# Moving the router-centring products from the query-feature bank in the first group to a free PSUM bank in the set-up phase, with the matching vector-engine copies and the clearing of `resid`

A Trainium2 kernel in raw Bass, reviewed for correctness before it was run.

## The reference

~~~python
import numpy as np
import jax
import jax.numpy as jnp
def _softmax(x, axis=-1):
    return jax.nn.softmax(x, axis=axis)
def _gelu(x):
    return jax.nn.gelu(x, approximate=True)
def _silu(x):
    return jax.nn.silu(x)
def _sigmoid(x):
    return jax.nn.sigmoid(x)
def _layernorm(x, axis=-1, eps=1e-05):
    m = jnp.mean(x, axis=axis, keepdims=True)
    v = jnp.var(x, axis=axis, keepdims=True)
    return (x - m) / jnp.sqrt(v + eps)
def _scatter_add(tgt, idx, src, axis=0):
    return tgt.at[idx].add(src)
def _segment_sum(src, seg, n):
    return jax.ops.segment_sum(src, seg, n)
kernel_name = 'mk_lm_tower_d1_tok_ids1024_r4_c0cdb6'
def setup_inputs(seed: int=0):
    np.random.seed(seed)
    _w = jnp.asarray
    def _rec_inputs():
        import jax
        import jax.numpy as jnp
        _rk = jax.random.key(seed)
        x = jax.random.randint(jax.random.fold_in(_rk, 1), (4, 1024), 0, 12564, jnp.int32)
        return x
    x = _rec_inputs()
    def _L0_tok_setup():
        import jax, jax.numpy as jnp
        import numpy as np
        VOCAB = 50257
        D_MODEL = 256
        N_BASES = 4
        B, S = (8, 2048)
        key = jax.random.key(seed)
        k1, k2, k3, k4 = jax.random.split(key, 4)
        x = jax.random.randint(k1, (B, S), 0, VOCAB, dtype=jnp.int32).astype(jnp.int64)
        coeff_weight = jax.random.normal(k2, (VOCAB, N_BASES), dtype=jnp.float32)
        base_embed_weight = jax.random.normal(k3, (N_BASES, D_MODEL), dtype=jnp.float32)
        lang_bias = jax.random.normal(k4, (N_BASES, D_MODEL), dtype=jnp.float32)
        return {'x': x, 'lang_id': 2, 'coeff_weight': coeff_weight, 'base_embed_weight': base_embed_weight, 'lang_bias': lang_bias}
    _L0_tok_all = _L0_tok_setup()
    _L0_tok_in = {k: v for k, v in _L0_tok_all.items() if k in ('coeff_weight', 'base_embed_weight', 'lang_bias')}
    del _L0_tok_all
    def _L0_attn_setup():
        import jax, jax.numpy as jnp
        import numpy as np
        import math
        B, S, D, H = (4, 512, 256, 16)
        DK = D // H
        key = jax.random.key(seed)
        ks = jax.random.split(key, 5)
        scale = 1.0 / math.sqrt(D)
        return {'x': jax.random.normal(ks[0], (B, S, D), dtype=jnp.float32), 'Wv': jax.random.normal(ks[1], (D, D), dtype=jnp.float32) * scale, 'bv': jax.random.normal(ks[2], (D,), dtype=jnp.float32) * scale, 'Wo': jax.random.normal(ks[3], (D, D), dtype=jnp.float32) * scale, 'bo': jax.random.normal(ks[4], (D,), dtype=jnp.float32) * scale}
    _L0_attn_all = _L0_attn_setup()
    _L0_attn_in = {k: v for k, v in _L0_attn_all.items() if k in ('Wv', 'bv', 'Wo', 'bo')}
    del _L0_attn_all
    def _L0_ffn_setup():
        import jax, jax.numpy as jnp
        import numpy as np
        NUM_EXPERTS = 8
        TOP_K = 2
        MOE_DIM = 512
        def _moe_forward(x, moe_router, moe_w13, moe_w2):
            b, s, d = x.shape
            x_flat = x.reshape(b * s, d)
            router_logits = jnp.einsum('td,de->te', x_flat, moe_router)
            topk_logits, topk_idx = jax.lax.top_k(router_logits, TOP_K)
            topk_weights = jax.nn.softmax(topk_logits, axis=-1).astype(x.dtype)
            tokens = x_flat.shape[0]
            expert_ids = topk_idx.reshape(tokens * TOP_K)
            dispatch_weights = topk_weights.reshape(tokens * TOP_K)
            sort_idx = jnp.argsort(expert_ids, axis=0)
            token_ids = jnp.arange(tokens * TOP_K, dtype=jnp.int32) // TOP_K
            token_ids_sort = token_ids[sort_idx]
            x_sort = x_flat[token_ids_sort]
            w_sort = dispatch_weights[sort_idx].astype(x_flat.dtype)
            group_sizes = jnp.bincount(expert_ids, length=NUM_EXPERTS).astype(jnp.int32)
            w13_out = jax.lax.ragged_dot(x_sort, moe_w13, group_sizes)
            gate, up = jnp.split(w13_out, [MOE_DIM], axis=-1)
            hidden = jax.nn.silu(gate) * up
            out_dispatch = jax.lax.ragged_dot(hidden, moe_w2, group_sizes)
            out_flat = jnp.zeros_like(x_flat).at[token_ids_sort].add(out_dispatch * w_sort[:, None], mode='drop')
            return out_flat.reshape(b, s, d)
        key = jax.random.key(seed)
        k1, k2, k3, k4 = jax.random.split(key, 4)
        B, S, D = (4, 512, 256)
        x = jax.random.normal(k1, (B, S, D), dtype=jnp.float32)
        moe_router = jax.random.normal(k2, (D, NUM_EXPERTS), dtype=jnp.float32) * 0.02
        moe_w13 = jax.random.normal(k3, (NUM_EXPERTS, D, 2 * MOE_DIM), dtype=jnp.float32) * 0.02
        moe_w2 = jax.random.normal(k4, (NUM_EXPERTS, MOE_DIM, D), dtype=jnp.float32) * 0.02
        return {'x': x, 'moe_router': moe_router, 'moe_w13': moe_w13, 'moe_w2': moe_w2}
    _L0_ffn_all = _L0_ffn_setup()
    _L0_ffn_in = {k: v for k, v in _L0_ffn_all.items() if k in ('moe_router', 'moe_w13', 'moe_w2')}
    del _L0_ffn_all
    return {'x': x, 'L0_tok_coeff_weight': _L0_tok_in['coeff_weight'], 'L0_tok_base_embed_weight': _L0_tok_in['base_embed_weight'], 'L0_tok_lang_bias': _L0_tok_in['lang_bias'], 'L0_attn_Wv': _L0_attn_in['Wv'], 'L0_attn_bv': _L0_attn_in['bv'], 'L0_attn_Wo': _L0_attn_in['Wo'], 'L0_attn_bo': _L0_attn_in['bo'], 'L0_ffn_moe_router': _L0_ffn_in['moe_router'], 'L0_ffn_moe_w13': _L0_ffn_in['moe_w13'], 'L0_ffn_moe_w2': _L0_ffn_in['moe_w2']}
def reference(x, L0_tok_coeff_weight, L0_tok_base_embed_weight, L0_tok_lang_bias, L0_attn_Wv, L0_attn_bv, L0_attn_Wo, L0_attn_bo, L0_ffn_moe_router, L0_ffn_moe_w13, L0_ffn_moe_w2):
    import jax
    import jax.numpy as jnp
    def _L0_tok_ref(x, lang_id, coeff_weight, base_embed_weight, lang_bias):
        import jax, jax.numpy as jnp
        import numpy as np
        VOCAB = 50257
        D_MODEL = 256
        N_BASES = 4
        B, S = (8, 2048)
        coeff = jax.nn.softmax(coeff_weight[x], axis=-1)
        bases = base_embed_weight + lang_bias
        scale = jnp.sqrt(jnp.asarray(bases.shape[1], dtype=bases.dtype))
        out = jnp.einsum('bsn,nd->bsd', coeff, bases) * scale
        out = out + lang_bias[lang_id] * 0.1
        return out
    def _L0_attn_ref(x, Wv, bv, Wo, bo):
        import jax, jax.numpy as jnp
        import numpy as np
        import math
        B, S, D, H = (4, 512, 256, 16)
        DK = D // H
        b, s, d = x.shape
        h, dk = (H, DK)
        p = jnp.einsum('bsd,ed->bse', x, Wv) + bv
        p = p.reshape(b, s, h, dk).transpose(0, 2, 1, 3)
        q = k = v = p
        scores = jnp.einsum('bhqd,bhkd->bhqk', q, k) / math.sqrt(dk)
        attn = jax.nn.softmax(scores, axis=-1)
        out = jnp.einsum('bhqk,bhkd->bhqd', attn, v)
        out = out.reshape(b, s, h * dk)
        return jnp.einsum('bsd,ed->bse', out, Wo) + bo
    def _L0_ffn_ref(x, moe_router, moe_w13, moe_w2):
        import jax, jax.numpy as jnp
        import numpy as np
        NUM_EXPERTS = 8
        TOP_K = 2
        MOE_DIM = 512
        def _moe_forward(x, moe_router, moe_w13, moe_w2):
            b, s, d = x.shape
            x_flat = x.reshape(b * s, d)
            router_logits = jnp.einsum('td,de->te', x_flat, moe_router)
            topk_logits, topk_idx = jax.lax.top_k(router_logits, TOP_K)
            topk_weights = jax.nn.softmax(topk_logits, axis=-1).astype(x.dtype)
            tokens = x_flat.shape[0]
            expert_ids = topk_idx.reshape(tokens * TOP_K)
            dispatch_weights = topk_weights.reshape(tokens * TOP_K)
            sort_idx = jnp.argsort(expert_ids, axis=0)
            token_ids = jnp.arange(tokens * TOP_K, dtype=jnp.int32) // TOP_K
            token_ids_sort = token_ids[sort_idx]
            x_sort = x_flat[token_ids_sort]
            w_sort = dispatch_weights[sort_idx].astype(x_flat.dtype)
            group_sizes = jnp.bincount(expert_ids, length=NUM_EXPERTS).astype(jnp.int32)
            w13_out = jax.lax.ragged_dot(x_sort, moe_w13, group_sizes)
            gate, up = jnp.split(w13_out, [MOE_DIM], axis=-1)
            hidden = jax.nn.silu(gate) * up
            out_dispatch = jax.lax.ragged_dot(hidden, moe_w2, group_sizes)
            out_flat = jnp.zeros_like(x_flat).at[token_ids_sort].add(out_dispatch * w_sort[:, None], mode='drop')
            return out_flat.reshape(b, s, d)
        return _moe_forward(x, moe_router, moe_w13, moe_w2)
    h = _L0_tok_ref(x, 2, L0_tok_coeff_weight, L0_tok_base_embed_weight, L0_tok_lang_bias)
    h = h + _L0_attn_ref(_layernorm(h, axis=-1), L0_attn_Wv, L0_attn_bv, L0_attn_Wo, L0_attn_bo)
    h = h + _L0_ffn_ref(_layernorm(h, axis=-1), L0_ffn_moe_router, L0_ffn_moe_w13, L0_ffn_moe_w2)
    return h
_drawn_inputs = setup_inputs
def setup_inputs(seed=0):
    import zlib
    import numpy as np
    out = dict(_drawn_inputs(seed))
    spreads = {}
    factors = {'L0_attn_bv': 8.0,
     'L0_attn_bo': 8.0,
     'L0_ffn_moe_router': 8.0,
     'L0_ffn_moe_w13': 8.0,
     'L0_ffn_moe_w2': 8.0}
    for name, (base, spread) in spreads.items():
        noise = np.random.default_rng([zlib.crc32(name.encode()), seed]).standard_normal(out[name].shape)
        drawn = base * np.exp(spread * noise) if base else spread * noise
        out[name] = jnp.asarray(drawn.astype(out[name].dtype))
    for name, factor in factors.items():
        out[name] = (out[name] * factor).astype(out[name].dtype)
    return out
~~~

## The kernel before

This version passed the check below.

Parts that the change does not touch are left out, as marked.

~~~python
import math
from contextlib import ExitStack
import concourse.bass as bass
from concourse import mybir
F32 = mybir.dt.float32
BF16 = mybir.dt.bfloat16
F16 = mybir.dt.float16
I32 = mybir.dt.int32
U32 = mybir.dt.uint32
ALU = mybir.AluOpType
ACT = mybir.ActivationFunctionType
X = mybir.AxisListType.X
ds = bass.ds
P = 128
NBATCH, S, D = 4, 1024, 256
T = NBATCH * S
NT = T // P
KT = S // P
H = 16
DK = D // H
NB = 4
NA = NB + 1
E, FF = 8, 512
PART = 32
NSPLIT = 6
HG = H // 4
XR0 = 64
XC0 = XR0 + NA
XROWS = XC0 + NB
QROWS = XROWS + NA * NA
ONE_PAIR = 0x3F803F80
NJ = D // DK
NR = S // NJ
ETILES = 2 * T // P + E
ECOLS = ETILES + 2
USUAL = ETILES - 4
SAFE = 40.0
XW = D + 2
DE = D + E
SLOTS = T // P
TROWS = 3 * P
FREE = 2
XBUF = 4
WIDE, BUFS, RING = 3, 2, 4
EARLY = 3
GROUPS = NBATCH * HG
GITEMS = 4 * 2 * KT
GQUADS = GITEMS // 4
ITEMS = GROUPS * GITEMS
UNITS = -(-ITEMS // WIDE)
EPS = 1e-5
ROOM = 11000
EXPERTS_ROOM = 7200
TINY = 1e-30
# ... lines 55 to 81 left out
def attention(g, ins, out, sem, tmp, early, late, initial):
    PS, w13, w2 = g.PS, ins["w13"], ins["w2"]
    wo_s = g.shared[:, EARLY * 4 * D + RING * WIDE * 512:].rearrange("p (c d) -> p c d", c=2)
    base_s, lb_s, cst_s = early("base_s", [NB, D]), early("lb_s", [NB, D]), early("cst_s", [NB, D])
    bt, bc, msum = g.bt_ext[:, 0:D], early("bc", [NB, D]), early("msum", [NB, 2])
    wvT_s, bc_bc = early("wvT_s", [P, 2, D]), early("bc_bc", [P, 2, NB, NB])
    m5T, bv_s = early("m5T", [P, 2, NA]), early("bv_s", [P, 2])
# ... lines 89 to 102 left out
    const_ready, gathered = sem("const_ready"), [sem(f"gathered{b}") for b in range(NBATCH)]
    kr_ready, kq_in, kr_copied, kr_saved = sem("kr_ready"), sem("kq_in"), sem("kr_copied"), sem("kr_saved")
    dve_out, pe_step, va_zeroed, xq_set = sem("w_dve_out"), sem("w_pe_step"), sem("va_zeroed"), sem("xq_set")
    submax, exped, xtok_ready, va_ready = sem("submax"), sem("exped"), sem("xtok_ready"), sem("va_ready")
# ... lines 107 to 111 left out
    u1, u2 = tmp("u1", [P, 512], BF16), tmp("u2", [P, 512], BF16)
    ures, rc = tmp("ures", [P, 512]), tmp("rc", [P, 2, E])
    first_rows = tmp.room[:, 0:XBUF * XW]
    assert tmp.at >= XBUF * XW
# ... lines 116 to 121 left out
    z, z_blk = tmp("z", [P, 2, 4, NJ // 2, NB]), tmp("z_blk", [P, 2, 2, P])
    h1s, xn, rows = tmp("h1s", [P, 2, 2, DE]), tmp("xn", [P, 2, D]), tmp("rows", [P, 2, 2, XW], I32)
    rows_h, rows_f = rows[:].bitcast(F16), rows[:].bitcast(F32)
    top, top_i, top_f = tmp("top", [P, 2, 8]), tmp("top_i", [P, 2, 8], U32), tmp("top_f", [P, 2, 2])
# ... lines 126 to 132 left out
    WB = 3
# ... lines 134 to 147 left out
    tile_hot = z_blk[:].rearrange("p g k r -> p (g k r)")[:, 0:4 * ECOLS].rearrange("p (k t) -> p k t", k=4)
    u_mm, u_read, u_step, qf_ready = sem("u_mm"), sem("u_read"), sem("u_step"), sem("qf_ready")
    scores_ready, exp_done, summed = sem("scores_ready"), sem("exp_done"), sem("a_summed")
    acc_copied = sem("acc_copied")
# ... lines 152 to 160 left out
    wo_in, blank_in, ex_in = sem("wo_in"), sem("blank_in"), sem("ex_in")
    router_mm, router_copied = sem("router_mm"), sem("router_copied")
    blk_ready, pair_mm, pair_copied = sem("blk_ready"), sem("pair_mm"), sem("pair_copied")
    near_ready, near_mm = sem("near_ready"), sem("near_mm")
# ... lines 165 to 167 left out
    ACC, UB = 6, 7
    LAST = GROUPS - 1
    BC, BCT, PROD, M5T, KMOV, MMASK = range(1, 7)
    ZT, TRI, TOT = 256, 288, 288 + 2 * E
# ... lines 172 to 178 left out
    BESIDE = W13 + EARLY
# ... lines 180 to 196 left out
    def sync(sp):
# ... lines 198 to 211 left out
        def weights_and_keys():
# ... lines 213 to 218 left out
            sp.dma_start(wvT_s[:], ins["wvT"].rearrange("(c p) e -> p c e", p=P)).then_inc(wv_in, 16)
            sp.dma_start(g.rt_s[:], ins["router"].rearrange("(c p) e -> p c e", p=P)).then_inc(later_in, 16)
            sp.dma_start(g.bo_col[:], ins["bo_col"]).then_inc(later_in, 16)
            sp.dma_start(g.bo_s[:], ins["bo"]).then_inc(later_in, 16)
            sp.dma_start(g.woT_s[:, :, 0:D], ins["woT"].rearrange("(c p) e -> p c e", p=P)).then_inc(later_in, 16)
            sp.dma_start(wo_s, ins["wo"].rearrange("(c p) d -> p c d", p=P)).then_inc(wo_in, 16)
            sp.wait_ge(kr_ready, 2)
            for n in range(NA):
                sp.dma_start(kq[XROWS + NA * n:XROWS + NA * n + NA, :],
                             kn[XR0:XC0, n, :]).then_inc(kq_in, 16)
            sp.wait_ge(kr_copied, 1)
            sp.dma_start(g.kr_rows, kr[XR0:XC0, :]).then_inc(kr_saved, 16)
            sp.wait_ge(router_copied, 3)
            sp.dma_start(g.resid[XC0:XROWS, :], g.bt_ext[:]).then_inc(ex_in, 16)
        def heads_of_batches():
            sp.wait_ge(heads_ready, 1)
# ... lines 235 to 262 left out
    def tensor(pe):
        def query_product(grp, half):
            n, b, hg = 2 * grp + half, grp // HG, grp % HG
            if n >= 1:
                pe.wait_ge(u_read, n)
            if initial and half == 0 and grp == 1:
                pe.wait_ge(pair_copied, KT // 2)
# ... lines 270 to 301 left out
        def fold(grp):
            pe.wait_ge(acc_copied, grp + 1)
            pe.wait_ge(u_read, min(2 * grp + 4, 2 * GROUPS))
            if grp >= 1:
                pe.wait_ge(rank_read, grp)
# ... lines 307 to 325 left out
        def tile_rows(grp, kk):
            t = tile_of(grp, kk)
            if initial and grp == 0:
                pe.wait_ge(ex_in, 16)
                pe.wait_ge(heads_ready, 1)
                pe.wait_ge(router_copied, 5)
            if initial and grp == HG:
                pe.wait_ge(heads_in, 16 * (NBATCH - 1))
            if kk == 0:
                pe.wait_ge(z_placed, grp + 1)
            else:
                pe.wait_ge(h_copied, 2 * grp + 1)
            pe.matmul(PS[:, UB, 0:DE], g.xT[0:XROWS, P * t:P * t + P], g.resid[:], start=True, stop=False)
            pe.matmul(PS[:, UB, 0:DE], z_blk[:, grp % 2, kk, :], g.pair[:, t % KT, :], start=False, stop=True).then_inc(h_mm, 1)
        def last_residuals():
            for kk in range(2):
                t = tile_of(LAST, kk)
                pe.matmul(PS[:, kk, 0:DE], g.xT[0:XROWS, P * t:P * t + P], g.resid[:], start=True, stop=False)
        def last_rows():
            pe.wait_ge(z_placed, LAST + 1)
            for kk in range(2):
                t = tile_of(LAST, kk)
                pe.matmul(PS[:, kk, 0:DE], z_blk[:, LAST % 2, kk, :], g.pair[:, t % KT, :], start=False, stop=True).then_inc(h_mm, 1)
        def slot_table():
            pe.wait_ge(hot_ready, 1)
            for k in range(4):
                pe.matmul(PS[:, 0, 0:ECOLS], row_hot[:, k, :], tile_hot[:, k, :], start=k == 0, stop=False)
            pe.wait_ge(table_copied, 1)
            pe.matmul(PS[:, 0, 0:ECOLS], table_f[:], g.ident[:, 0:ECOLS], start=False, stop=True).then_inc(table_turned, 1)
        def rank(grp):
            pe.wait_ge(chosen_ready, grp + 1)
            pe.wait_ge(u_read, min(2 * grp + 6, 2 * GROUPS))
            batch = preparing(grp + 1, 1)
            if batch is not None:
                pe.wait_ge(xT_copied, 2 * batch + 1)
            batch = preparing(grp + 1, 2)
            if batch is not None:
                pe.wait_ge(xq_copied, batch + 1)
            if initial and grp + 1 == GROUPS - HG:
                pe.wait_ge(flag_set, 1)
            pick = chosen[:].rearrange("p t e -> p (t e)")
            pe.matmul(PS[:, UB, TRI:TRI + 2 * E], g.tri_b[:], pick, start=True, stop=True)
            pe.matmul(PS[:, UB, TOT:TOT + 2 * E], g.ones_b[:], pick, start=True, stop=True).then_inc(rank_mm, 1)
        def pair_product(k):
            pe.wait_ge(blk_ready, k + 1)
            if k >= 1:
                pe.wait_ge(pair_copied, k)
            if k == KT // 2:
                pe.wait_ge(u_read, 4)
            for c in range(2):
                last = pe.matmul(PS[:, UB, 0:DE], m_blk[:, k % 2, c].rearrange("p h j n -> p (h j n)"),
                                 g.woT_s[:, c, :], start=c == 0, stop=c == 1)
            last.then_inc(pair_mm, 1)
        def router_mean():
            pe.wait_ge(later_in, 64)
            pe.wait_ge(u_read, 2)
            for c in range(2):
                last = pe.matmul(PS[:, UB, 0:E], g.ones[:], g.rt_s[:, c, :], start=c == 0, stop=c == 1)
            last.then_inc(router_mm, 1)
        def router_products():
            pe.wait_ge(wo_in, 16)
            pe.wait_ge(router_copied, 1)
            for c in range(2):
                for k in range(2):
                    pe.matmul(PS[:, UB, 16 + E * c:16 + E * c + E], wo_s[:, k, P * c:P * c + P], rc[:, k, :],
                              start=k == 0, stop=k == 1)
            for k in range(2):
                last = pe.matmul(PS[0:NB, UB, 48:48 + E], g.bcT[:, k, :], rc[:, k, :], start=k == 0, stop=k == 1)
            last.then_inc(router_mm, 1)
        def bias_rows():
            pe.wait_ge(router_copied, 4)
            for c in range(2):
                pe.matmul(PS[0:H, UB, 64:64 + DE], g.m_rep[:, :, NB], g.woT_s[:, c, :], start=c == 0, stop=False)
            pe.matmul(PS[0:H, UB, 64:64 + D], g.ones[0:1, 0:H], g.bo_s[:], start=False, stop=False)
            for c in range(2):
                last = pe.matmul(PS[0:H, UB, 64 + D:64 + DE], bo_wide[:, c, :], rc[:, c, :], start=False, stop=c == 1)
            last.then_inc(router_mm, 1)
        def turn_tokens(batch, half, bank):
            pe.wait_ge(xtok_ready, batch + 1)
            for t in range(4):
                last = pe.transpose(PS[0:QROWS, bank, P * t:P * t + P], xtok[:, 4 * half + t, :], g.ident[:])
            last.then_inc(xT_mm, 1)
        def turn_keys(batch, bank):
            pe.wait_ge(ak_ready, batch + 1)
            for t in range(KT):
                last = pe.transpose(PS[:, bank, :].bitcast(BF16)[:, P * t:P * t + P],
                                    ak_rep[:, t].rearrange("p k r -> p (k r)"), g.identb[:])
            last.then_inc(ak_mm, 1)
        def own_scores(batch, bank):
            pe.wait_ge(xT_copied, 2 * batch + 2)
            for c in range(2):
                last = pe.matmul(PS[PART * c:PART * c + H, bank, :], kq[XR0:QROWS, :],
                                 g.xT[XR0:QROWS, S * batch + 512 * c:S * batch + 512 * c + 512], start=True, stop=True)
            last.then_inc(own_mm, 1)
        def weights_and_keys():
            pe.wait_ge(dve_out, BC)
            for c in range(2):
                last = pe.transpose(PS[:, 0, NB * c:NB * c + NB], bc[:, P * c:P * c + P], g.ident[0:NB, 0:NB])
            last.then_inc(pe_step, 1)
            pe.wait_ge(dve_out, BCT)
            pe.wait_ge(wv_in, 16)
            for c in range(2):
                for k in range(2):
                    last = pe.matmul(PS[:, 1, NB * c:NB * c + NB], wvT_s[:, k, P * c:P * c + P], g.bcT[:, k, :],
                                     start=k == 0, stop=k == 1)
            last.then_inc(pe_step, 1)
            pe.wait_ge(dve_out, PROD)
            for k in range(2):
                last = pe.matmul(PS[:, 3, 0:NB * NB], g.ones[:], bc_bc[:, k].rearrange("p m n -> p (m n)"),
                                 start=k == 0, stop=k == 1)
            last.then_inc(pe_step, 1)
            pe.wait_ge(dve_out, KMOV)
            for k in range(2):
                last = pe.matmul(PS[XR0:XC0, 4, :], m5T[:, k, :], kmov[:, k].rearrange("p h r -> p (h r)"),
                                 start=k == 0, stop=k == 1)
            last.then_inc(pe_step, 1)
            for k in range(2):
                last = pe.matmul(PS[0:PART, 6, :], m5_rows[:, k, :], kmov[:, k].rearrange("p h r -> p (h r)"),
                                 start=k == 0, stop=k == 1)
            last.then_inc(pe_step, 1)
            pe.wait_ge(dve_out, MMASK)
            for k in range(2):
                last = pe.matmul(PS[:, 5, 0:H * NA], mod_sel[:], mmask[:, k].rearrange("p h n -> p (h n)"),
                                 start=k == 0, stop=k == 1)
            last.then_inc(pe_step, 1)
        def warm(bank, count):
            for _ in range(count):
                pe.matmul(PS[:, bank, :], g.xq[XR0:P, 0:P], g.xq[XR0:P, 0:512], start=True, stop=True)
        def worst_own():
            pe.wait_ge(all_ready, 1)
            pe.transpose(PS[0:1, UB, 0:H], all_own[:], g.ident[0:H, 0:H]).then_inc(all_mm, 1)
        def after(quad):
            grp, at = quad // GQUADS, quad % GQUADS
            if initial and grp == 0:
                if at == 0:
                    router_mean()
                if at == 1:
                    router_products()
                if at == 3:
                    bias_rows()
                    pe.wait_ge(router_copied, 5)
                if at in (4, 5, 6, 7):
                    pair_product(at - 4)
                if at in (11, 12, 13, 14):
                    pair_product(at - 7)
            f = first_gap(grp)
            second = f + 4 if grp == LAST else f + 6
            if grp >= 1:
                if at == f:
                    fold(grp - 1)
                if at == f + 1:
                    turn(grp - 1)
                if at in (f + 3, second):
                    tile_rows(grp - 1, int(at == second))
            if at in (f + 7, f + 9) and 1 <= grp < GROUPS - 1:
                query_product(grp + 1, int(at == f + 9))
            if at in (8, 10) and grp == 0:
                query_product(1, int(at == 10))
            ready = max(12, f + 10)
            if at == ready and preparing(grp, 1):
                pe.wait_ge(u_read, 2 * grp + 4)
                turn_tokens(preparing(grp, 1), 0, UB)
            if at == ready and preparing(grp, 2):
                pe.wait_ge(u_read, 2 * grp + 4)
                turn_keys(preparing(grp, 2), UB)
            if at == ready and initial and grp == GROUPS - HG:
                pe.wait_ge(u_read, 2 * grp + 4)
                worst_own()
            if at == (10 if grp == LAST else 14) and grp >= 1:
                rank(grp - 1)
            if at == 15 and preparing(grp, 1):
                pe.wait_ge(rank_read, grp)
                turn_tokens(preparing(grp, 1), 1, UB)
            if at == 15 and preparing(grp, 2):
                pe.wait_ge(rank_read, grp)
                own_scores(preparing(grp, 2), UB)
        def first_gap(grp):
            return next(at for at in (1, 2, 3) if gap_follows(GQUADS * grp + at))
        def gap_follows(quad):
            return quad % 3 == 2
        if initial:
            weights_and_keys()
            pe.wait_ge(xq_set, 1)
            warm(UB, 12)
            turn_tokens(0, 0, 0)
            turn_tokens(0, 1, 1)
            turn_keys(0, 2)
            pe.wait_ge(kq_in, 16 * NA)
            pe.wait_ge(kr_copied, 1)
            own_scores(0, 4)
            warm(UB, 5)
        query_product(0, 0)
        if initial:
            warm(ACC, 4)
        query_product(0, 1)
        if initial:
            warm(ACC, 2)
        for u in range(BUFS - 1):
            scores(u)
        if initial:
            warm(ACC, 6)
        quad, waiting = 0, None
        for u in range(UNITS):
            if u + BUFS - 1 < UNITS:
                scores(u + BUFS - 1)
            if waiting is not None:
                after(waiting)
                waiting = None
            while 4 * quad + 3 < WIDE * u and 4 * quad + 3 < ITEMS:
                sums(quad)
                if gap_follows(quad) and quad % GQUADS != GQUADS - 1:
                    waiting = quad
                else:
                    after(quad)
                quad += 1
        if waiting is not None:
            after(waiting)
        while quad < ITEMS // 4:
            sums(quad)
            after(quad)
            quad += 1
        last_residuals()
        fold(LAST)
        warm(4, 2)
        turn(LAST)
        warm(4, 4)
        last_rows()
        warm(4, 6)
        rank(LAST)
        pe.wait_ge(pos_ready, GROUPS)
        warm(4, 11)
        slot_table()
        warm(4, 8)
        pe.wait_ge(near_ready, 1)
        pe.matmul(PS[0:1, 5, 0:1], near_p[:], g.ones[:, 0:1], start=True, stop=True).then_inc(near_mm, 1)
        for n in range(18):
            pe.matmul(PS[:, 0, :], g.ones_b[:], g.ak[:, 0:512], start=True, stop=True)
    def gpsimd(pool):
        def low(n):
            pool.wait_ge(w_hi, n + 1)
            pool.tensor_tensor(pieces[n][2], raw(n), pieces[n][1], ALU.subtract).then_inc(w_lo, 1)
        def note(grp):
            pool.wait_ge(pos_ready, grp + 1)
            for k in range(2):
# ... lines 570 to 583 left out
        def constants():
# ... lines 585 to 592 left out
            step(pool.affine_select(picks, picks, [[-8, 2], [-32, 4], [-1, 8]], ALU.not_equal, 1.0, 0, 1))
            step(pool.affine_select(tri_f[:], g.ones[:], [[1, P]], ALU.is_gt, 0.0, 0, -1))
            step(pool.tensor_copy(g.tri_b[:], tri_f[:]))
            step(pool.memset(g.ones_b[:], 1.0))
# ... lines 597 to 701 left out
    def vector(dve):
        link = Chain(dve, dve_step)
        def query_features(grp, half):
# ... lines 705 to 707 left out
            dve.wait_ge(u_step, 2 * n + 1)
            dve.scalar_tensor_tensor(ures[:], u1[:], g.part_c[:, 0:1], PS[:, UB, :], ALU.mult, ALU.add).then_inc(u_read, 1)
            dve.wait_ge(u_read, n + 1)
            dve.tensor_copy(u2[:], ures[:]).then_inc(u_step, 1)
            dve.wait_ge(u_step, 2 * n + 2)
# ... lines 713 to 736 left out
        def copy_rows(grp, kk):
            dve.wait_ge(h_mm, 2 * grp + kk + 1)
            if kk == 0 and grp >= 2:
                dve.wait_ge(h_stored[grp % 2], 16 * (grp // 2))
            dve.tensor_copy(h1s[:, grp % 2, kk, :], PS[:, kk if grp == LAST else UB, 0:DE]).then_inc(h_copied, 1)
        def choose(grp):
            logit = h1s[:, grp % 2, :, D:DE]
            dve.wait_ge(h_copied, 2 * grp + 2)
            for kk in range(2):
# ... lines 746 to 920 left out
            dve.tensor_copy(g.xT[XR0:QROWS, S * batch + 512 * half:S * batch + 512 * half + 512],
                            PS[XR0:QROWS, UB, :]).then_inc(xT_copied, 1)
        def keys_out(batch):
            dve.wait_ge(ak_mm, batch + 1)
            dve.tensor_copy(g.ak[:, S * batch:S * batch + S], PS[:, UB, :].bitcast(BF16)).then_inc(ak_copied, 1)
            dve.tensor_copy(g.xq[0:32, S * batch:S * batch + S].rearrange("p (j r) -> p j r", j=NJ),
                            PS[0:32, UB, :].bitcast(BF16).rearrange("p (r j) -> p j r", j=NJ)).then_inc(xq_copied, 1)
        def own_top(batch, bank):
            dve.wait_ge(own_mm, batch + 1)
            for c in range(2):
                last = dve.tensor_reduce(own[:, c, batch:batch + 1], PS[PART * c:PART * c + H, bank, :].unsqueeze(1), X, ALU.max)
            last.then_inc(own_read, 1)
        def shift_rows(batch):
            dve.wait_ge(own_read, batch + 1)
            link(dve.tensor_tensor(own[:, 2, batch:batch + 1], own[:, 0, batch:batch + 1], own[:, 1, batch:batch + 1], ALU.max))
            link(dve.tensor_scalar(shift_p[:, batch:batch + 1], own[:, 2, batch:batch + 1], -1.0, None, ALU.mult))
            dve.tensor_scalar(g.krb[PART:PART + H, batch % 2, :], g.pat[:], shift_p[:, batch:batch + 1], None, ALU.mult).then_inc(krb_ready, 1)
        def worst_ready():
            dve.tensor_reduce(all_own[:], own[:, 2, :].unsqueeze(1), X, ALU.max).then_inc(all_ready, 1)
        def flag_out():
            dve.wait_ge(all_mm, 1)
            link(dve.tensor_reduce(worst[:, 0:1], PS[0:1, UB, 0:H], X, ALU.max))
            link(dve.tensor_scalar(worst[:, 1:2], worst[:, 0:1], SAFE, None, ALU.is_le))
            dve.tensor_scalar(g.flag[:], worst[:, 1:2], -1.0, 1.0, ALU.mult, ALU.add).then_inc(flag_set, 1)
        def weights_and_keys():
            def give(instruction):
                instruction.then_inc(dve_out, 1)
            dve.memset(g.krb[:], 0.0)
            dve.memset(g.ones[:], 1.0)
            dve.memset(xtok[:, :, 0:XR0], 0.0)
            dve.wait_ge(const_ready, 1)
            link(dve.tensor_scalar(g.ident[:], mod_i[:], float(P), None, ALU.is_equal))
            link(dve.tensor_copy(g.identb[:], g.ident[:]))
            dve.wait_ge(const_ready, 2)
            link(dve.tensor_scalar(head_i[:], head_i[:], 4, None, ALU.logical_shift_right))
            link(dve.tensor_scalar(head_mask[:], head_i[:], 0.0, None, ALU.is_equal))
            dve.memset(g.va[:], 0.0).then_inc(va_zeroed, 1)
            dve.wait_ge(small_in, 16 * 7)
            link(dve.tensor_tensor(base_s[:], base_s[:], lb_s[:], ALU.add))
            link(dve.tensor_scalar(cst_s[:], cst_s[:], 0.1, None, ALU.mult))
            link(dve.scalar_tensor_tensor(bt, base_s[:], float(D) ** 0.5, cst_s[:], ALU.mult, ALU.add))
            link(dve.reduce_sum(msum[:, 0:1], bt, X))
            link(dve.tensor_scalar(msum[:, 1:2], msum[:, 0:1], -1.0 / D, None, ALU.mult))
            give(dve.tensor_scalar(bc[:], bt, msum[:, 1:2], None, ALU.add))
            dve.memset(kq[XR0:QROWS, :], 0.0).then_inc(kr_ready, 1)
            dve.memset(rep[:], 0.0)
            dve.memset(m5_rows[:], 0.0)
            dve.wait_ge(pe_step, 1)
            give(dve.tensor_copy(g.bcT[:], PS[:, 0, 0:2 * NB].rearrange("p (c n) -> p c n", c=2)))
            dve.wait_ge(dve_out, BCT)
            give(dve.tensor_tensor(bc_bc[:], g.bcT[:].unsqueeze(3).to_broadcast([P, 2, NB, NB]),
                                   g.bcT[:].unsqueeze(2).to_broadcast([P, 2, NB, NB]), ALU.mult))
            dve.memset(g.xq[:].bitcast(U32), ONE_PAIR).then_inc(xq_set, 1)
            dve.wait_ge(pe_step, 2)
            dve.tensor_copy(m5T[:, :, NB:NA], bv_s[:].unsqueeze(2))
            give(dve.tensor_copy(m5T[:, :, 0:NB], PS[:, 1, 0:2 * NB].rearrange("p (c n) -> p c n", c=2)))
            dve.wait_ge(dve_out, M5T)
            link(dve.tensor_scalar(rep[:, :, 0:NSPLIT * NA].rearrange("p c (s n) -> p c s n", n=NA),
                                   m5T[:].unsqueeze(2).to_broadcast([P, 2, NSPLIT, NA]), 1.0 / DK ** 0.5, None, ALU.mult))
            dve.tensor_copy(m5_rows[:, :, 0:NSPLIT * NA].rearrange("p c (s n) -> p c s n", n=NA),
                            m5T[:].unsqueeze(2).to_broadcast([P, 2, NSPLIT, NA]))
            for c in range(2):
                last = dve.tensor_tensor(kmov[:, c], rep[:, c].unsqueeze(1).to_broadcast([P, H, PART]),
                                         head_mask[:, c].unsqueeze(2).to_broadcast([P, H, PART]), ALU.mult)
            give(last)
            for c in range(2):
                dve.tensor_tensor(mmask[:, c], m5T[:, c].unsqueeze(1).to_broadcast([P, H, NA]),
                                  head_mask[:, c].unsqueeze(2).to_broadcast([P, H, NA]), ALU.mult)
            link(dve.tensor_scalar(mod_i[:], mod_i[:], DK - 1, None, ALU.bitwise_and))
            give(dve.tensor_scalar(mod_sel[:], mod_i[:], 0.0, None, ALU.is_equal))
            dve.wait_ge(pe_step, 3)
            link(dve.tensor_scalar(g.vb[:], PS[:, 3, 0:NB * NB], 1.0 / D, None, ALU.mult))
            dve.memset(ak_one[:, :, NSPLIT * NA:PART], 0.0)
            dve.wait_ge(const_ready, 3)
            dve.tensor_copy(g.row_no[:], g.iota_p[:])
            link(dve.tensor_scalar(g.iota_p[:], g.iota_p[:], PART - 1, None, ALU.bitwise_and))
            link(dve.tensor_copy(g.part_r[:], g.iota_p[:]))
            for col, lowest in ((0, 3 * NA), (1, 5 * NA)):
                dve.tensor_scalar(g.part_c[:, col:col + 1], g.part_r[:], float(lowest), -1.0, ALU.is_ge, ALU.mult)
            dve.memset(g.pat[:], 0.0).then_inc(dve_step, 1)
            link.n += 1
            dve.wait_ge(dve_step, link.n)
            ones_at = g.pat[:].rearrange("p (h r) -> p h r", h=H)[:, :, 0:NSPLIT * NA]
            ones_at = ones_at.rearrange("p h (s n) -> p h s n", n=NA)[:, :, :, NB]
            dve.tensor_copy(ones_at, g.ident[0:H, 0:H].unsqueeze(2).to_broadcast([H, H, NSPLIT]))
            for c in range(2):
                dve.tensor_copy(g.j_mask[:, c].rearrange("p (q j) -> p q j", q=2),
                                head_mask[:, c].rearrange("p (j q) -> p q j", q=2))
            dve.wait_ge(pe_step, 4)
            dve.tensor_copy(kn[XR0:XC0], PS[XR0:XC0, 4, :].rearrange("p (h r) -> p r h", h=H)[:, 0:NA]).then_inc(kr_ready, 1)
            tokens_shifted(0)
            dve.tensor_copy(kr[XR0:XC0, :], PS[XR0:XC0, 4, :]).then_inc(kr_copied, 1)
            tokens_varied(0)
            tokens_normal(0)
            tokens_split(0)
            dve.wait_ge(pe_step, 5)
            k_rows = PS[0:PART, 6, :]
            link(dve.tensor_copy(k1[:], k_rows))
            link(dve.scalar_tensor_tensor(kres[:], k1[:], g.part_c[0:PART, 0:1], k_rows, ALU.mult, ALU.add))
            link(dve.tensor_copy(k2[:], kres[:]))
            dve.scalar_tensor_tensor(g.krb[0:PART, 0, :], k2[:], g.part_c[0:PART, 1:2], kres[:], ALU.mult, ALU.add)
            own_top(0, 4)
            shift_rows(0)
            dve.wait_ge(pe_step, 6)
            dve.tensor_copy(g.m_rep[:].rearrange("p h n -> p (h n)"), PS[:, 5, 0:H * NA])
        def pair_blocks(k):
            for c in range(2):
                last = dve.tensor_tensor(m_blk[:, k % 2, c], g.m_rep[:, 2 * k:2 * k + 2, 0:NB].unsqueeze(2).to_broadcast([P, 2, NJ, NB]),
                                         g.j_mask[:, c].unsqueeze(1).unsqueeze(3).to_broadcast([P, 2, NJ, NB]), ALU.mult)
            last.then_inc(blk_ready, 1)
        def pair_out(k):
            dve.wait_ge(pair_mm, k + 1)
            dve.tensor_copy(g.pair[:, k, :], PS[:, UB, 0:DE]).then_inc(pair_copied, 1)
        def router_out():
            dve.wait_ge(later_in, 64)
            dve.wait_ge(router_mm, 1)
            dve.scalar_tensor_tensor(rc[:], PS[:, UB, 0:E].unsqueeze(1).to_broadcast([P, 2, E]), -1.0 / D, g.rt_s[:],
                                     ALU.mult, ALU.add).then_inc(router_copied, 1)
            dve.wait_ge(router_mm, 2)
            dve.tensor_copy(g.bt_ext[:, D:DE], PS[0:NB, UB, 48:48 + E]).then_inc(router_copied, 1)
            dve.tensor_copy(g.woT_s[:, :, D:DE], PS[:, UB, 16:16 + 2 * E].rearrange("p (c e) -> p c e", c=2)).then_inc(router_copied, 1)
            dve.tensor_copy(bo_wide[:], g.bo_col[:].unsqueeze(2).to_broadcast([P, 2, H])).then_inc(router_copied, 1)
            dve.wait_ge(router_mm, 3)
            dve.tensor_copy(g.resid[0:H, :], PS[0:H, UB, 64:64 + DE]).then_inc(router_copied, 1)
        def pairs_first():
            pair_blocks(0)
            pair_blocks(1)
            router_out()
            for k in range(KT // 2):
                pair_out(k)
                pair_blocks(k + 2)
        def pairs_last():
            for k in range(KT // 2, KT):
                pair_out(k)
                if k + 2 < KT:
                    pair_blocks(k + 2)
        if initial:
            weights_and_keys()
        query_features(0, 0)
        query_features(0, 1)
        if initial:
            dve.scalar_tensor_tensor(g.krb[0:PART, 1, :], k2[:], g.part_c[0:PART, 1:2], kres[:], ALU.mult, ALU.add)
            dve.memset(g.resid[:], 0.0)
            pairs_first()
        for grp in range(GROUPS):
            if preparing(grp - 1, 1):
                tokens_out(preparing(grp - 1, 1), 1)
            if preparing(grp - 1, 2):
                own_top(preparing(grp - 1, 2), UB)
            if grp == (1 if initial else 0):
                if initial:
                    dve.wait_ge(consts_ready, 1)
                link(dve.tensor_copy(run[:, 0, 0, :], g.expert_base[:]))
            if grp >= 2:
                normalise(grp - 2)
            if grp >= 1:
                fold_out(grp - 1)
            if grp >= 2:
                normal_rows(grp - 2)
            if grp == 1:
                dve.wait_ge(blk_zeroed, 1)
            if grp >= 1:
                place_blocks(grp - 1)
            if grp >= 2:
                places_out(grp - 2)
            if grp >= 1:
                copy_rows(grp - 1, 0)
            if grp == LAST:
                rows_cleared()
            if preparing(grp, 0):
                tokens_shifted(preparing(grp, 0))
            if preparing(grp, 1):
                tokens_normal(preparing(grp, 1))
            if preparing(grp, 2):
                tokens_split(preparing(grp, 2))
            if preparing(grp, 3):
                shift_rows(preparing(grp, 3))
            if initial and grp == GROUPS - HG:
                worst_ready()
            if grp >= 1:
                copy_rows(grp - 1, 1)
            if grp + 1 < GROUPS:
                query_features(grp + 1, 0)
            crowded = preparing(grp, 1) or preparing(grp, 2)
            if grp >= 1 and not crowded:
                choose(grp - 1)
            if grp + 1 < GROUPS:
                query_features(grp + 1, 1)
            if grp >= 1 and crowded:
# ... lines 1110 to 1151 left out
def row_maxima(g, sem, tmp):
    PS = g.PS
# ... lines 1154 to 1234 left out
def experts(g, out, sem, tmp, lows_left):
    PS = g.PS
# ... lines 1237 to 1250 left out
    YB, HTB = (6, 7), 0
# ... lines 1252 to 1421 left out
def tower(nc, ins, out):
    with ExitStack() as whole:
        def held(name, shape, dt=F32):
            return whole.enter_context(nc.sbuf_tensor(name, shape, dt))
        made = {}
        def sem(name):
            if name not in made:
                made[name] = whole.enter_context(nc.semaphore(name))
            return made[name]
        g = Parts()
        g.PS = whole.enter_context(nc.psum_tensor("PS", [P, 8, 512], F32))
        g.xrows = nc.dram_tensor("xrows", (T, XW), I32, kind="Internal").ap()
        g.kr_rows = nc.dram_tensor("kr_rows", (NA, H * PART), F32, kind="Internal").ap()
        g.slots = nc.dram_tensor("slots", (TROWS * P, 1), I32, kind="Internal").ap()
# ... lines 1436 to 1439 left out
        g.tri_b, g.ones_b = held("tri_b", [P, P], BF16), held("ones_b", [P, P], BF16)
        g.ones = held("ones", [P, P])
        g.iota_i, g.iota_r = held("iota_i", [P, P], I32), held("iota_r", [P, P])
        g.spare_row, g.blank = held("spare_row", [P, ECOLS]), held("blank", [P, P], I32)
# ... lines 1444 to 1451 left out
        g.ring = g.shared[:, EARLY * 4 * D:EARLY * 4 * D + RING * WIDE * 512]
        g.pair, g.resid = held("pair", [P, KT, DE]), held("resid", [XROWS, DE])
        g.xT = held("xT", [QROWS, T])
        g.woT_s, g.bt_ext, g.bcT = held("woT_s", [P, 2, DE]), held("bt_ext", [NB, DE]), held("bcT", [P, 2, NB])
        g.rt_s, g.bo_col, g.bo_s = held("rt_s", [P, 2, E]), held("bo_col_s", [P, 2]), held("bo_s", [1, D])
        g.m_rep, g.j_mask = held("m_rep", [P, H, NA]), held("j_mask", [P, 2, NJ])
        g.krb, g.pat, g.xq = held("krb", [P, 2, H * PART], BF16), held("pat", [H, H * PART], BF16), held("xq", [P, T], BF16)
# ... lines 1459 to 1512 left out
def kernel(**inputs):
# ... lines 1514 to 1535 left out
    ins = {name: nc.dram_tensor(name, a.shape, mb.dt.from_np(a.dtype), kind="ExternalInput").ap()
           for name, a in arrays.items()}
    out = nc.dram_tensor("out", (T + 2 * P, D), F32, kind="ExternalOutput").ap()
# ... lines 1539 to 1542 left out
~~~

## The change

The router mean and router products used to run beside the first group's attention. They took turns with the query features in bank `UB` and held back the pair products. This version issues them at the end of the tensor engine's `weights_and_keys`, into unused columns of bank 3, and splits `router_out` into three vector steps placed where the results arrive. Only `bias_rows` stays in the attention loop, now at quad 0. `g.resid` is zeroed early so that the vector engine has less to do between the first query features and the pair blocks.

~~~diff
--- before.py
+++ after.py
@@ -377,21 +377,21 @@
                                  g.woT_s[:, c, :], start=c == 0, stop=c == 1)
             last.then_inc(pair_mm, 1)
         def router_mean():
             pe.wait_ge(later_in, 64)
-            pe.wait_ge(u_read, 2)
+            pe.wait_ge(kr_ready, 2)
             for c in range(2):
-                last = pe.matmul(PS[:, UB, 0:E], g.ones[:], g.rt_s[:, c, :], start=c == 0, stop=c == 1)
+                last = pe.matmul(PS[:, 3, 16:16 + E], g.ones[:], g.rt_s[:, c, :], start=c == 0, stop=c == 1)
             last.then_inc(router_mm, 1)
         def router_products():
             pe.wait_ge(wo_in, 16)
             pe.wait_ge(router_copied, 1)
             for c in range(2):
                 for k in range(2):
-                    pe.matmul(PS[:, UB, 16 + E * c:16 + E * c + E], wo_s[:, k, P * c:P * c + P], rc[:, k, :],
+                    pe.matmul(PS[:, 3, 64 + E * c:64 + E * c + E], wo_s[:, k, P * c:P * c + P], rc[:, k, :],
                               start=k == 0, stop=k == 1)
             for k in range(2):
-                last = pe.matmul(PS[0:NB, UB, 48:48 + E], g.bcT[:, k, :], rc[:, k, :], start=k == 0, stop=k == 1)
+                last = pe.matmul(PS[0:NB, 3, 96:96 + E], g.bcT[:, k, :], rc[:, k, :], start=k == 0, stop=k == 1)
             last.then_inc(router_mm, 1)
         def bias_rows():
             pe.wait_ge(router_copied, 4)
             for c in range(2):
@@ -447,8 +447,10 @@
             for k in range(2):
                 last = pe.matmul(PS[:, 5, 0:H * NA], mod_sel[:], mmask[:, k].rearrange("p h n -> p (h n)"),
                                  start=k == 0, stop=k == 1)
             last.then_inc(pe_step, 1)
+            router_mean()
+            router_products()
         def warm(bank, count):
             for _ in range(count):
                 pe.matmul(PS[:, bank, :], g.xq[XR0:P, 0:P], g.xq[XR0:P, 0:512], start=True, stop=True)
         def worst_own():
@@ -457,13 +459,11 @@
         def after(quad):
             grp, at = quad // GQUADS, quad % GQUADS
             if initial and grp == 0:
                 if at == 0:
-                    router_mean()
-                if at == 1:
-                    router_products()
+                    pe.wait_ge(u_read, 2)
+                    bias_rows()
                 if at == 3:
-                    bias_rows()
                     pe.wait_ge(router_copied, 5)
                 if at in (4, 5, 6, 7):
                     pair_product(at - 4)
                 if at in (11, 12, 13, 14):
@@ -519,8 +519,9 @@
             warm(ACC, 4)
         query_product(0, 1)
         if initial:
             warm(ACC, 2)
+            pe.wait_ge(router_copied, 3)
         for u in range(BUFS - 1):
             scores(u)
         if initial:
             warm(ACC, 6)
@@ -963,8 +964,9 @@
             link(dve.tensor_scalar(msum[:, 1:2], msum[:, 0:1], -1.0 / D, None, ALU.mult))
             give(dve.tensor_scalar(bc[:], bt, msum[:, 1:2], None, ALU.add))
             dve.memset(kq[XR0:QROWS, :], 0.0).then_inc(kr_ready, 1)
             dve.memset(rep[:], 0.0)
+            dve.memset(g.resid[:], 0.0)
             dve.memset(m5_rows[:], 0.0)
             dve.wait_ge(pe_step, 1)
             give(dve.tensor_copy(g.bcT[:], PS[:, 0, 0:2 * NB].rearrange("p (c n) -> p c n", c=2)))
             dve.wait_ge(dve_out, BCT)
@@ -1010,8 +1012,9 @@
             dve.tensor_copy(kn[XR0:XC0], PS[XR0:XC0, 4, :].rearrange("p (h r) -> p r h", h=H)[:, 0:NA]).then_inc(kr_ready, 1)
             tokens_shifted(0)
             dve.tensor_copy(kr[XR0:XC0, :], PS[XR0:XC0, 4, :]).then_inc(kr_copied, 1)
             tokens_varied(0)
+            router_mean_out()
             tokens_normal(0)
             tokens_split(0)
             dve.wait_ge(pe_step, 5)
             k_rows = PS[0:PART, 6, :]
@@ -1022,31 +1025,34 @@
             own_top(0, 4)
             shift_rows(0)
             dve.wait_ge(pe_step, 6)
             dve.tensor_copy(g.m_rep[:].rearrange("p h n -> p (h n)"), PS[:, 5, 0:H * NA])
+            router_products_out()
         def pair_blocks(k):
             for c in range(2):
                 last = dve.tensor_tensor(m_blk[:, k % 2, c], g.m_rep[:, 2 * k:2 * k + 2, 0:NB].unsqueeze(2).to_broadcast([P, 2, NJ, NB]),
                                          g.j_mask[:, c].unsqueeze(1).unsqueeze(3).to_broadcast([P, 2, NJ, NB]), ALU.mult)
             last.then_inc(blk_ready, 1)
         def pair_out(k):
             dve.wait_ge(pair_mm, k + 1)
             dve.tensor_copy(g.pair[:, k, :], PS[:, UB, 0:DE]).then_inc(pair_copied, 1)
-        def router_out():
+        def router_mean_out():
             dve.wait_ge(later_in, 64)
             dve.wait_ge(router_mm, 1)
-            dve.scalar_tensor_tensor(rc[:], PS[:, UB, 0:E].unsqueeze(1).to_broadcast([P, 2, E]), -1.0 / D, g.rt_s[:],
+            dve.scalar_tensor_tensor(rc[:], PS[:, 3, 16:16 + E].unsqueeze(1).to_broadcast([P, 2, E]), -1.0 / D, g.rt_s[:],
                                      ALU.mult, ALU.add).then_inc(router_copied, 1)
+        def router_products_out():
             dve.wait_ge(router_mm, 2)
-            dve.tensor_copy(g.bt_ext[:, D:DE], PS[0:NB, UB, 48:48 + E]).then_inc(router_copied, 1)
-            dve.tensor_copy(g.woT_s[:, :, D:DE], PS[:, UB, 16:16 + 2 * E].rearrange("p (c e) -> p c e", c=2)).then_inc(router_copied, 1)
+            dve.tensor_copy(g.bt_ext[:, D:DE], PS[0:NB, 3, 96:96 + E]).then_inc(router_copied, 1)
+            dve.tensor_copy(g.woT_s[:, :, D:DE], PS[:, 3, 64:64 + 2 * E].rearrange("p (c e) -> p c e", c=2)).then_inc(router_copied, 1)
             dve.tensor_copy(bo_wide[:], g.bo_col[:].unsqueeze(2).to_broadcast([P, 2, H])).then_inc(router_copied, 1)
+        def bias_rows_out():
             dve.wait_ge(router_mm, 3)
             dve.tensor_copy(g.resid[0:H, :], PS[0:H, UB, 64:64 + DE]).then_inc(router_copied, 1)
         def pairs_first():
             pair_blocks(0)
             pair_blocks(1)
-            router_out()
+            bias_rows_out()
             for k in range(KT // 2):
                 pair_out(k)
                 pair_blocks(k + 2)
         def pairs_last():
@@ -1059,9 +1065,8 @@
         query_features(0, 0)
         query_features(0, 1)
         if initial:
             dve.scalar_tensor_tensor(g.krb[0:PART, 1, :], k2[:], g.part_c[0:PART, 1:2], kres[:], ALU.mult, ALU.add)
-            dve.memset(g.resid[:], 0.0)
             pairs_first()
         for grp in range(GROUPS):
             if preparing(grp - 1, 1):
                 tokens_out(preparing(grp - 1, 1), 1)
~~~

## The check

The check is the build for the chip, then a run in the instruction-level simulator with its race detector on. The run must end, and the outputs must be finite and agree with the reference within bounds. The ways it can end:

A. it passes
B. a data race: two accesses to the same memory (SBUF, PSUM or DRAM) that nothing orders, a PSUM bank conflict among them
C. a semaphore race: a wait that different increments can meet, or an increment or clear that is not ordered with a wait and can change what the wait sees
D. deadlock or hang: instructions wait on each other for ever, whether the build finds the cycle, the simulator stops, or the run times out
E. NaN or inf turns up in an output or on the way
F. wrong values: finite, but they differ from the reference by more than the check allows
G. a read of memory that was never written or still holds another tile's data, or an access out of bounds
H. the build refuses the kernel: no space, an operand or instruction that the hardware rules do not allow, or a check of the builder such as low-precision accumulation
I. the chip stops the program with an error

## The review, before the run

**Bank 3 against its earlier content.** The tensor engine wrote `PS[:, 3, 0:NB * NB]` (third `pe_step`). The vector engine reads it into `g.vb` inside `link(...)`, which waits for completion. The `kn` copy that raises `kr_ready` to 2 comes later on the same engine. `router_mean` waits `kr_ready, 2`, so its write at 16:24 follows that read. The only visible increments are the `kq` memset and the `kn` copy, both on the vector engine, so 2 has one meaning.

**Bank 3, hand to hand.**
- `router_mm` 1 leads to the `rc` read, which gives `router_copied` 1.
- `router_products` waits for that 1, then writes 64:80 and 96:104, giving `router_mm` 2.
- The `bt_ext` and `woT_s` copies give `router_copied` 2 and 3.
- Scores use six banks (`WIDE` 3 × `BUFS` 2), and `pe.wait_ge(router_copied, 3)` stands before any of them.

No tensor write meets a vector read in bank 3. The Trainium skill's page "PSUM — Partial Sum Buffer" says `start` clears only the written-bits of the bank, not its data. Each group here finishes before the next starts, so finished columns survive.

**Columns.** 16:24, 64:72, 72:80 and 96:104 are disjoint. The vector slices match: `16:16 + E`, `64:64 + 2 * E`, `96:96 + E`.

**Deadlock.** The tensor engine now blocks in `router_products` on `router_copied` 1. That needs the vector engine past `tokens_shifted(0)` and `tokens_varied(0)`. The first tensor work on tokens is `turn_tokens`, which waits for `xtok_ready`, set later in the chain, so those two steps should not need it. `router_mean_out` waits for `router_mm` 1, which needs `kr_ready` 2 (already given) and `later_in` 64. The four DMAs behind 64, and the `wo` DMA, are issued before the queue's `kr_ready` wait. `pe_step` 5 and 6 are signalled before the router code. `own_top(0, 4)` needs `own_scores`, which precedes the wait for `router_copied` 3. `router_products_out` needs only `router_mm` 2. No cycle is visible.

**`UB` in group 0.** At quad 0, `pe.wait_ge(u_read, 2)` frees the bank, and `bias_rows` waits for `router_copied` 4. Nothing writes `UB` at quads 1 to 3. Quad 3 waits for `router_copied` 5 before `pair_product(0)` at quad 4. The vector engine reaches `bias_rows_out` after two `pair_blocks`, which need no tensor work.

**Operands of `bias_rows`.** `m_rep` is copied before `router_products_out`, so `router_copied` 4 covers it. `rc`, `woT_s[:, :, D:DE]` and `bo_wide` are covered too. `bo_s` is covered by the earlier `later_in` wait.

**`resid`.** The memset precedes increments 1 to 3 on the vector engine. The DMA into `XC0:XROWS` waits for 3, and rows 0:H are written at 5. `tile_rows` waits for `ex_in` and 5. The memset remains first.

**Counts.** `router_mm` reaches 3 and `router_copied` 5, in the same order as before. The tensor engine waits on the latter with 1, 3, 4, 5, always rising. All changed paths run only when `initial`.

**Names and numerics.** The new nested functions are all defined before `weights_and_keys()` is called. Operands, dtypes and products are unchanged.

**Least trust.** `router_copied` 3 now comes before `query_features(0, ...)` and before the last read of `k2` and `kres`. Formerly it came after them. The sync queue waits for 3 and goes on to code that is not shown. A later DMA there over the early buffers would race if it had leaned on that order; the next visible wait is `heads_ready`. Likewise `bo_wide` and `rc` are written sooner, which would matter only if they share bytes with set-up buffers. `rc` follows `ures` in `tmp`, and the `first_rows` overlay appears to serve the end of the run. Nothing visible turns either into a fault.

Chances: A 77%, B 9%, C 2%, D 4%, E 1%, F 4%, G 1%, H 1%, I 1%.

Forecast: A

## The result

The version passed the check.

## An earlier try

An earlier version of this change failed with a data race:

~~~text
PsumBankConflict: PSUM bank conflict (core 0): PE WRITE(PS) and the earlier DVE READ(PS) both use PSUM bank 3, partitions 0-31, and nothing orders them: the earlier instruction is DVE instruction #31 and engine PE is only synchronized with DVE instructions through #30. Two engines may not access one 2048-byte PSUM bank within the same 32-partition quadrant at the same time, reads included and whether or not their bytes overlap (here partitions 0-127 on DVE and 0-127 on PE): the bank is one single-ported RAM per partition and the hardware does not arbitrate. On trn2 the NEFF runs to completion and NRT reports TRAINIUM_NC_ERROR_TYPE_PSUM_COLLISION (NRT_EXEC_COMPLETED_WITH_ERR, code 1004), a colliding read can return corrupted data and a colliding Activation or DVE write is mostly dropped; measured for every pairing of a PE write, an Activation read or write and a DVE read or write in one block, clean across quadrants and across banks. Order the two with a semaphore wait, or put them on different banks. (neuron-cc's scheduler fences such pairs, in a pass concourse does not run; Tile serializes the accesses to each PSUM bank.)
[cut]
~~~

From that version to this one:

~~~diff
--- before.py
+++ after.py
@@ -372,18 +372,19 @@
                 pe.wait_ge(pair_copied, k)
             if k == KT // 2:
                 pe.wait_ge(u_read, 4)
             for c in range(2):
                 last = pe.matmul(PS[:, UB, 0:DE], m_blk[:, k % 2, c].rearrange("p h j n -> p (h j n)"),
                                  g.woT_s[:, c, :], start=c == 0, stop=c == 1)
             last.then_inc(pair_mm, 1)
         def router_mean():
             pe.wait_ge(later_in, 64)
+            pe.wait_ge(kr_ready, 2)
             for c in range(2):
                 last = pe.matmul(PS[:, 3, 16:16 + E], g.ones[:], g.rt_s[:, c, :], start=c == 0, stop=c == 1)
             last.then_inc(router_mm, 1)
         def router_products():
             pe.wait_ge(wo_in, 16)
             pe.wait_ge(router_copied, 1)
             for c in range(2):
                 for k in range(2):
                     pe.matmul(PS[:, 3, 64 + E * c:64 + E * c + E], wo_s[:, k, P * c:P * c + P], rc[:, k, :],
@@ -958,18 +959,19 @@
             dve.wait_ge(small_in, 16 * 7)
             link(dve.tensor_tensor(base_s[:], base_s[:], lb_s[:], ALU.add))
             link(dve.tensor_scalar(cst_s[:], cst_s[:], 0.1, None, ALU.mult))
             link(dve.scalar_tensor_tensor(bt, base_s[:], float(D) ** 0.5, cst_s[:], ALU.mult, ALU.add))
             link(dve.reduce_sum(msum[:, 0:1], bt, X))
             link(dve.tensor_scalar(msum[:, 1:2], msum[:, 0:1], -1.0 / D, None, ALU.mult))
             give(dve.tensor_scalar(bc[:], bt, msum[:, 1:2], None, ALU.add))
             dve.memset(kq[XR0:QROWS, :], 0.0).then_inc(kr_ready, 1)
             dve.memset(rep[:], 0.0)
+            dve.memset(g.resid[:], 0.0)
             dve.memset(m5_rows[:], 0.0)
             dve.wait_ge(pe_step, 1)
             give(dve.tensor_copy(g.bcT[:], PS[:, 0, 0:2 * NB].rearrange("p (c n) -> p c n", c=2)))
             dve.wait_ge(dve_out, BCT)
             give(dve.tensor_tensor(bc_bc[:], g.bcT[:].unsqueeze(3).to_broadcast([P, 2, NB, NB]),
                                    g.bcT[:].unsqueeze(2).to_broadcast([P, 2, NB, NB]), ALU.mult))
             dve.memset(g.xq[:].bitcast(U32), ONE_PAIR).then_inc(xq_set, 1)
             dve.wait_ge(pe_step, 2)
             dve.tensor_copy(m5T[:, :, NB:NA], bv_s[:].unsqueeze(2))
@@ -1058,19 +1060,18 @@
                 pair_out(k)
                 if k + 2 < KT:
                     pair_blocks(k + 2)
         if initial:
             weights_and_keys()
         query_features(0, 0)
         query_features(0, 1)
         if initial:
             dve.scalar_tensor_tensor(g.krb[0:PART, 1, :], k2[:], g.part_c[0:PART, 1:2], kres[:], ALU.mult, ALU.add)
-            dve.memset(g.resid[:], 0.0)
             pairs_first()
         for grp in range(GROUPS):
             if preparing(grp - 1, 1):
                 tokens_out(preparing(grp - 1, 1), 1)
             if preparing(grp - 1, 2):
                 own_top(preparing(grp - 1, 2), UB)
             if grp == (1 if initial else 0):
                 if initial:
                     dve.wait_ge(consts_ready, 1)
~~~

## Which parts matter

Each of these was run through the same check:

- the change without its part at lines 381 to 383 (from `pe.wait_ge(u_read, 2)`) of the kernel before: deadlocked ("DeadlockException: Deadlock detected! / simulate(): machine quiescent with 29 timeline(s) still parked — deadlock: /   core 0 I-12360: parked on DeviceAcquire { device: Engine { engine: PE, component: WAIT_STAGE }, role: OTHER, parts: DeviceParts { mask: 65535, mode: 0 } }")
- the change without its part at lines 390 to 451 (from `pe.matmul(PS[:, UB, 16 + E * c:16 + E * c + E], wo_s[:, k, P * c:P * c`) of the kernel before: deadlocked ("DeadlockException: Deadlock detected! / simulate(): machine quiescent with 53 timeline(s) still parked — deadlock: /   core 0 I-12372: parked on DeviceAcquire { device: Engine { engine: PE, component: WAIT_STAGE }, role: OTHER, parts: DeviceParts { mask: 65535, mode: 0 } }")

## Why

**Bank 3 after the `g.vb` read.** This was the riskiest place, and the earlier try decides it. There `router_mean` waited only for `later_in`. The last wait of the tensor engine on the vector engine was `pe.wait_ge(dve_out, MMASK)`, met by the write of `mod_sel`. Counting the vector instructions of that earlier version from `dve.memset(g.krb[:], 0.0)`, without waits, `mod_sel` is 30 and the read of `PS[:, 3, 0:NB * NB]` into `g.vb` is 31. The tool names the same pair: "DVE instruction #31" and "synchronized with DVE instructions through #30". Disjoint columns (0:16 against 16:24) did not help, because the conflict is per bank and quadrant.

`pe.wait_ge(kr_ready, 2)` closes it. The second visible increment rides on the copy into `kn`, which follows the `g.vb` read on the vector engine.

**The rest of bank 3.** `router_products` waits for `router_copied` 1, carried by the `rc` instruction that reads 16:24. The reads of 96:104 and 64:80 carry increments 2 and 3, and `pe.wait_ge(router_copied, 3)` stands before the first `scores(u)`. Each accumulation group ends before the next `start` in that bank, so a cleared written-bit costs nothing. Whether that last wait is needed, or whether `scores` already waits for later vector work, is not run.

**`UB` and the deadlock.** One run kept `pe.wait_ge(u_read, 2)` and bank `UB` in `router_mean` while its call stood in `weights_and_keys`. On the tensor engine that wait comes before `query_product(0, 0)`. On the vector engine `router_mean_out` comes before `query_features(0, 0)`, which gives `u_read`. The tensor engine waits for `u_read`, and the vector engine waits for `router_mm` 1, which only the matmuls behind that wait give. That run deadlocked. In the full change the `u_read` wait moves with the one router step that still writes `UB`, to just before `bias_rows` at quad 0.

**The calls themselves.** The other run lacked the new calls and the bank 3 outputs of `router_products`. Only `bias_rows` could then raise `router_mm`. On the tensor engine it comes after `pe.wait_ge(router_copied, 3)`; on the vector engine `router_mean_out` stops at `router_mm` 1 before it can give any `router_copied`. That run deadlocked too. Placing the calls earlier, before the product that gives `pe_step` 4, would also block: `kr_ready` 2 comes after `dve.wait_ge(pe_step, 4)`. This is not run.

**`resid`.** The sync queue waits for `router_copied` 3 and then writes `g.resid[XC0:XROWS, :]`. The change lets that count arrive inside the vector engine's `weights_and_keys`. The earlier try still had `dve.memset(g.resid[:], 0.0)` after `query_features(0, 1)`, so the DMA could have met the memset or been wiped by it. That try stopped at the bank conflict first, so this second fault is read from the code, not run. With the memset beside the one of `rep`, it precedes all the `router_copied` increments. Rows 0:H are written at increment 5.

**Not settled.** The bodies of `scores`, `Chain` and the token steps are left out. The pass covers them as wholes.

## On a chip

No chip run is shown, so neither the speed this move is meant to gain nor the order on hardware is measured. The Trainium skill's page "PSUM — Partial Sum Buffer" says the chip does not arbitrate when two engines access one bank and quadrant at once: the run goes on to its end with an error status, and data can be wrong. So safety there rests on the semaphore waits that the detector accepted.

## The review in hindsight

The forecast was right. The step that decided it was the first one: the review named the old reader of bank 3 (`g.vb`), and showed that `router_mean` cannot write before `kr_ready` 2, which follows that read on the vector engine. That is exactly the pair on which the earlier try failed.

The `resid` paragraph also closed the second hazard with lines: the memset comes before increments 1 to 3, and the DMA waits for 3. The deadlock paragraph checked that the `router_mm` 1 for which `router_mean_out` waits needs nothing the vector engine gives later. The run that kept the `u_read` wait shows how that goes wrong.

The trust put last in hidden uses of the early buffers could not be closed from the printed lines, and the pass answers it. No real flaw shows.

## What to carry to other kernels

When a product moves into free columns of a PSUM bank, find the last access before it and the first access after it, read or write, to any column of that bank by another engine, and name the waits that keep the product between them; disjoint columns do not separate two engines. Check too that no accumulation group is open in that bank. When work moves earlier, its old waits must be re-derived: one that was harmless in the loop can become a cycle if its increment now lies behind the moved work. Follow every semaphore the moved code raises to its other waiters, since a count that arrives sooner can also release them sooner.
